# Reordering of the tail of sequences 2 and 3 on all four compute engines, with the waits on the shared MISC bank adjusted

A Trainium2 kernel in raw Bass, reviewed for correctness before it was run.

## The reference

~~~python
import numpy as np
import jax
import jax.numpy as jnp
def _softmax(x, axis=-1):
    return jax.nn.softmax(x, axis=axis)
def _gelu(x):
    return jax.nn.gelu(x, approximate=True)
def _silu(x):
    return jax.nn.silu(x)
def _sigmoid(x):
    return jax.nn.sigmoid(x)
def _layernorm(x, axis=-1, eps=1e-05):
    m = jnp.mean(x, axis=axis, keepdims=True)
    v = jnp.var(x, axis=axis, keepdims=True)
    return (x - m) / jnp.sqrt(v + eps)
def _scatter_add(tgt, idx, src, axis=0):
    return tgt.at[idx].add(src)
def _segment_sum(src, seg, n):
    return jax.ops.segment_sum(src, seg, n)
kernel_name = 'mk_seq_preln_d1_jaxref_r8_27410b'
def setup_inputs(seed: int=0):
    np.random.seed(seed)
    _w = jnp.asarray
    def _L0_attn_setup():
        import jax, jax.numpy as jnp
        import numpy as np
        D_MODEL = 256
        D_STATE = 128
        D_CONV = 4
        EXPAND = 2
        HEADDIM = 64
        D_INNER = EXPAND * D_MODEL
        NHEADS = D_INNER // HEADDIM
        CONV_DIM = D_INNER + 2 * D_STATE
        IN_PROJ = 2 * D_INNER + 2 * D_STATE + NHEADS
        INTER = 704
        EPS = 1e-06
        CHUNK = 128
        def rmsnorm(x, w, eps=EPS):
            var = jnp.mean(jnp.square(x), axis=-1, keepdims=True)
            return x * jax.lax.rsqrt(var + eps) * w
        def dw_causal_conv(x, w, b):
            xt = jnp.transpose(x, (0, 2, 1))
            xt = jnp.pad(xt, ((0, 0), (0, 0), (D_CONV - 1, 0)))
            y = jax.lax.conv_general_dilated(xt, w[:, None, :], window_strides=(1,), padding='VALID', feature_group_count=w.shape[0], dimension_numbers=('NCH', 'OIH', 'NCH'))
            y = y + b[None, :, None]
            return jnp.transpose(y, (0, 2, 1))
        def segsum(x):
            T = x.shape[-1]
            xx = jnp.broadcast_to(x[..., None], (*x.shape, T))
            xx = jnp.where(jnp.tril(jnp.ones((T, T), bool), -1), xx, 0.0)
            s = jnp.cumsum(xx, axis=-2)
            return jnp.where(jnp.tril(jnp.ones((T, T), bool), 0), s, -jnp.inf)
        def ssd(x, dt, A, Bm, Cm):
            b, l, h, p = x.shape
            n = Bm.shape[-1]
            c = l // CHUNK
            xr = x.reshape(b, c, CHUNK, h, p)
            dtr = dt.reshape(b, c, CHUNK, h)
            Br = Bm.reshape(b, c, CHUNK, n)
            Cr = Cm.reshape(b, c, CHUNK, n)
            dA = jnp.transpose(dtr * A, (0, 3, 1, 2))
            A_cum = jnp.cumsum(dA, axis=-1)
            L = jnp.exp(segsum(dA))
            xdt = xr * dtr[..., None]
            Y_diag = jnp.einsum('bcln,bcsn,bhcls,bcshp->bclhp', Cr, Br, L, xdt)
            decay_states = jnp.exp(A_cum[..., -1:] - A_cum)
            states = jnp.einsum('bcln,bhcl,bclhp->bchpn', Br, decay_states, xdt)
            A_last = A_cum[..., -1]
            decay_chunk = jnp.exp(segsum(jnp.pad(A_last, ((0, 0), (0, 0), (1, 0)))))
            states_cat = jnp.concatenate([jnp.zeros_like(states[:, :1]), states], axis=1)
            new_states = jnp.einsum('bhzc,bchpn->bzhpn', decay_chunk, states_cat)
            prev = new_states[:, :-1]
            state_decay = jnp.exp(A_cum)
            Y_off = jnp.einsum('bcln,bchpn,bhcl->bclhp', Cr, prev, state_decay)
            return (Y_diag + Y_off).reshape(b, l, h, p)
        key = jax.random.key(seed)
        ks = jax.random.split(key, 10)
        B, L = (2, 256)
        s = 0.02
        return {'hidden_states': jax.random.normal(ks[0], (B, L, D_MODEL), jnp.float32), 'norm1_w': jnp.ones((D_MODEL,), jnp.float32), 'in_proj_w': jax.random.normal(ks[1], (D_MODEL, IN_PROJ), jnp.float32) * s, 'conv_w': jax.random.normal(ks[2], (CONV_DIM, D_CONV), jnp.float32) * 0.1, 'conv_b': jnp.zeros((CONV_DIM,), jnp.float32), 'dt_bias': jax.random.uniform(ks[3], (NHEADS,), jnp.float32, -4.0, -1.0), 'A_log': jnp.log(jnp.arange(1, NHEADS + 1, dtype=jnp.float32)), 'D_param': jnp.ones((NHEADS,), jnp.float32), 'mixer_norm_w': jnp.ones((D_INNER,), jnp.float32), 'out_proj_w': jax.random.normal(ks[4], (D_INNER, D_MODEL), jnp.float32) * s, 'norm2_w': jnp.ones((D_MODEL,), jnp.float32), 'gate_w': jax.random.normal(ks[5], (D_MODEL, INTER), jnp.float32) * s, 'up_w': jax.random.normal(ks[6], (D_MODEL, INTER), jnp.float32) * s, 'down_w': jax.random.normal(ks[7], (INTER, D_MODEL), jnp.float32) * s}
    _L0_attn_in = _L0_attn_setup()
    def _L0_ffn_setup():
        import jax, jax.numpy as jnp
        import numpy as np
        E = 8
        TOP_K = 2
        D = 256
        M = 896
        B, S = (2, 256)
        key = jax.random.key(seed)
        kx, kg, k1, k2, k3 = jax.random.split(key, 5)
        x = jax.random.normal(kx, (B, S, D), dtype=jnp.float32)
        gate_w = jax.random.normal(kg, (D, E), dtype=jnp.float32) / np.sqrt(D)
        w1 = jax.random.normal(k1, (E, D, M), dtype=jnp.float32) / np.sqrt(D)
        w2 = jax.random.normal(k2, (E, M, D), dtype=jnp.float32) / np.sqrt(M)
        w3 = jax.random.normal(k3, (E, D, M), dtype=jnp.float32) / np.sqrt(D)
        return {'x': x, 'gate_w': gate_w, 'w1': w1, 'w2': w2, 'w3': w3}
    _L0_ffn_in = _L0_ffn_setup()
    _d = {'L0_attn_hidden_states': _L0_attn_in['hidden_states'], 'L0_attn_norm1_w': _L0_attn_in['norm1_w'], 'L0_attn_in_proj_w': _L0_attn_in['in_proj_w'], 'L0_attn_conv_w': _L0_attn_in['conv_w'], 'L0_attn_conv_b': _L0_attn_in['conv_b'], 'L0_attn_dt_bias': _L0_attn_in['dt_bias'], 'L0_attn_A_log': _L0_attn_in['A_log'], 'L0_attn_D_param': _L0_attn_in['D_param'], 'L0_attn_mixer_norm_w': _L0_attn_in['mixer_norm_w'], 'L0_attn_out_proj_w': _L0_attn_in['out_proj_w'], 'L0_attn_norm2_w': _L0_attn_in['norm2_w'], 'L0_attn_gate_w': _L0_attn_in['gate_w'], 'L0_attn_up_w': _L0_attn_in['up_w'], 'L0_attn_down_w': _L0_attn_in['down_w'], 'L0_ffn_gate_w': _L0_ffn_in['gate_w'], 'L0_ffn_w1': _L0_ffn_in['w1'], 'L0_ffn_w2': _L0_ffn_in['w2'], 'L0_ffn_w3': _L0_ffn_in['w3']}
    _x0 = _d['L0_attn_hidden_states']
    _d['L0_attn_hidden_states'] = jax.random.normal(jax.random.fold_in(jax.random.key(seed), 1), (4, 512, 256), dtype=_x0.dtype)
    del _x0
    return _d
def reference(L0_attn_hidden_states, L0_attn_norm1_w, L0_attn_in_proj_w, L0_attn_conv_w, L0_attn_conv_b, L0_attn_dt_bias, L0_attn_A_log, L0_attn_D_param, L0_attn_mixer_norm_w, L0_attn_out_proj_w, L0_attn_norm2_w, L0_attn_gate_w, L0_attn_up_w, L0_attn_down_w, L0_ffn_gate_w, L0_ffn_w1, L0_ffn_w2, L0_ffn_w3):
    def _L0_attn_ref(hidden_states, norm1_w, in_proj_w, conv_w, conv_b, dt_bias, A_log, D_param, mixer_norm_w, out_proj_w, norm2_w, gate_w, up_w, down_w):
        import jax, jax.numpy as jnp
        import numpy as np
        D_MODEL = 256
        D_STATE = 128
        D_CONV = 4
        EXPAND = 2
        HEADDIM = 64
        D_INNER = EXPAND * D_MODEL
        NHEADS = D_INNER // HEADDIM
        CONV_DIM = D_INNER + 2 * D_STATE
        IN_PROJ = 2 * D_INNER + 2 * D_STATE + NHEADS
        INTER = 704
        EPS = 1e-06
        CHUNK = 128
        def rmsnorm(x, w, eps=EPS):
            var = jnp.mean(jnp.square(x), axis=-1, keepdims=True)
            return x * jax.lax.rsqrt(var + eps) * w
        def dw_causal_conv(x, w, b):
            xt = jnp.transpose(x, (0, 2, 1))
            xt = jnp.pad(xt, ((0, 0), (0, 0), (D_CONV - 1, 0)))
            y = jax.lax.conv_general_dilated(xt, w[:, None, :], window_strides=(1,), padding='VALID', feature_group_count=w.shape[0], dimension_numbers=('NCH', 'OIH', 'NCH'))
            y = y + b[None, :, None]
            return jnp.transpose(y, (0, 2, 1))
        def segsum(x):
            T = x.shape[-1]
            xx = jnp.broadcast_to(x[..., None], (*x.shape, T))
            xx = jnp.where(jnp.tril(jnp.ones((T, T), bool), -1), xx, 0.0)
            s = jnp.cumsum(xx, axis=-2)
            return jnp.where(jnp.tril(jnp.ones((T, T), bool), 0), s, -jnp.inf)
        def ssd(x, dt, A, Bm, Cm):
            b, l, h, p = x.shape
            n = Bm.shape[-1]
            c = l // CHUNK
            xr = x.reshape(b, c, CHUNK, h, p)
            dtr = dt.reshape(b, c, CHUNK, h)
            Br = Bm.reshape(b, c, CHUNK, n)
            Cr = Cm.reshape(b, c, CHUNK, n)
            dA = jnp.transpose(dtr * A, (0, 3, 1, 2))
            A_cum = jnp.cumsum(dA, axis=-1)
            L = jnp.exp(segsum(dA))
            xdt = xr * dtr[..., None]
            Y_diag = jnp.einsum('bcln,bcsn,bhcls,bcshp->bclhp', Cr, Br, L, xdt)
            decay_states = jnp.exp(A_cum[..., -1:] - A_cum)
            states = jnp.einsum('bcln,bhcl,bclhp->bchpn', Br, decay_states, xdt)
            A_last = A_cum[..., -1]
            decay_chunk = jnp.exp(segsum(jnp.pad(A_last, ((0, 0), (0, 0), (1, 0)))))
            states_cat = jnp.concatenate([jnp.zeros_like(states[:, :1]), states], axis=1)
            new_states = jnp.einsum('bhzc,bchpn->bzhpn', decay_chunk, states_cat)
            prev = new_states[:, :-1]
            state_decay = jnp.exp(A_cum)
            Y_off = jnp.einsum('bcln,bchpn,bhcl->bclhp', Cr, prev, state_decay)
            return (Y_diag + Y_off).reshape(b, l, h, p)
        B, L, _ = hidden_states.shape
        res = hidden_states
        h = rmsnorm(hidden_states, norm1_w)
        zxbcdt = h @ in_proj_w
        z = zxbcdt[..., :D_INNER]
        xBC = zxbcdt[..., D_INNER:D_INNER + CONV_DIM]
        dt = jax.nn.softplus(zxbcdt[..., -NHEADS:] + dt_bias)
        xBC = jax.nn.silu(dw_causal_conv(xBC, conv_w, conv_b))
        xs = xBC[..., :D_INNER].reshape(B, L, NHEADS, HEADDIM)
        Bm = xBC[..., D_INNER:D_INNER + D_STATE]
        Cm = xBC[..., D_INNER + D_STATE:]
        A = -jnp.exp(A_log)
        y = ssd(xs, dt, A, Bm, Cm)
        y = y + D_param[None, None, :, None] * xs
        y = y.reshape(B, L, D_INNER)
        y = rmsnorm(y * jax.nn.silu(z), mixer_norm_w)
        h1 = res + y @ out_proj_w
        h2 = rmsnorm(h1, norm2_w)
        mlp = jax.nn.silu(h2 @ gate_w) * (h2 @ up_w) @ down_w
        return h1 + mlp
    def _L0_ffn_ref(x, gate_w, w1, w2, w3):
        import jax, jax.numpy as jnp
        import numpy as np
        E = 8
        TOP_K = 2
        D = 256
        M = 896
        B, S = (2, 256)
        b, s, d = x.shape
        x_flat = x.reshape(-1, d)
        router_logits = x_flat @ gate_w
        router_probs = jax.nn.softmax(router_logits, axis=-1)
        topk_w, topk_idx = jax.lax.top_k(router_probs, TOP_K)
        topk_w = topk_w / jnp.sum(topk_w, axis=-1, keepdims=True)
        idx_flat = topk_idx.reshape(-1)
        sort_idx = jnp.argsort(idx_flat)
        x_rep_sort = jnp.take(x_flat, sort_idx // TOP_K, axis=0)
        group_sizes = jnp.bincount(idx_flat, length=E).astype(jnp.int32)
        h = jax.lax.ragged_dot(x_rep_sort, w1, group_sizes)
        h = jax.nn.silu(h) * jax.lax.ragged_dot(x_rep_sort, w3, group_sizes)
        out_sort = jax.lax.ragged_dot(h, w2, group_sizes)
        inv_sort_idx = jnp.argsort(sort_idx)
        out_rep = jnp.take(out_sort, inv_sort_idx, axis=0).reshape(-1, TOP_K, d)
        out = jnp.einsum('tkd,tk->td', out_rep, topk_w)
        return out.reshape(b, s, d)
    x = L0_attn_hidden_states
    x = x + _L0_attn_ref(_layernorm(x, axis=-1), L0_attn_norm1_w, L0_attn_in_proj_w, L0_attn_conv_w, L0_attn_conv_b, L0_attn_dt_bias, L0_attn_A_log, L0_attn_D_param, L0_attn_mixer_norm_w, L0_attn_out_proj_w, L0_attn_norm2_w, L0_attn_gate_w, L0_attn_up_w, L0_attn_down_w)
    x = x + _L0_ffn_ref(_layernorm(x, axis=-1), L0_ffn_gate_w, L0_ffn_w1, L0_ffn_w2, L0_ffn_w3)
    return x
_drawn_inputs = setup_inputs
def setup_inputs(seed=0):
    import zlib
    import numpy as np
    out = dict(_drawn_inputs(seed))
    spreads = {'L0_attn_norm1_w': (1.0, 0.2),
     'L0_attn_conv_b': (0.0, 0.1),
     'L0_attn_D_param': (1.0, 0.2),
     'L0_attn_mixer_norm_w': (1.0, 0.2),
     'L0_attn_norm2_w': (1.0, 0.6)}
    factors = {'L0_attn_dt_bias': 8.0, 'L0_attn_A_log': 7.854}
    for name, (base, spread) in spreads.items():
        noise = np.random.default_rng([zlib.crc32(name.encode()), seed]).standard_normal(out[name].shape)
        drawn = base * np.exp(spread * noise) if base else spread * noise
        out[name] = jnp.asarray(drawn.astype(out[name].dtype))
    for name, factor in factors.items():
        out[name] = (out[name] * factor).astype(out[name].dtype)
    return out
~~~

## The kernel before

This version passed the check below.

Parts that the change does not touch are left out, as marked.

~~~python
from contextlib import ExitStack
import numpy as np
import concourse.bass as bass
from concourse import mybir
P = 128
SEQS, SEQ = 4, 512
TOKENS = SEQS * SEQ
CH = SEQ // P
D = 256
KD = D // P
INNER = 512
HEADS, HD = 8, 64
STATE = 128
CONV = INNER + 2 * STATE
CB = CONV // P
TAPS = 4
PROJ = 2 * INNER + 2 * STATE + HEADS
INTER = 704
JB = -(-INTER // P)
REST = INTER - (JB - 1) * P
assert 2 * REST == P
E, TOP = 8, 2
M = 896
MB = M // P
SQ = 32
WARM_START, WARM_LAST, WARM_ROWS = 5, 8, 4
HALF = M // 2
HR = P // 2
PURE, MIXED = TOKENS * TOP // P, E // 2
TILES = PURE + MIXED
MIX_AT = tuple(PURE - 13 + 4 * m for m in range(MIXED))
LIST = TOKENS // P
assert MIX_AT[0] > LIST and MIX_AT[-1] < TILES - 1
EXPERT = 2 * KD * M + MB * D
DW = D + E
EARLY = 2
assert EARLY == 2 and E % 2 == 0 and TILES % 2 == 0
LN_EPS, RMS_EPS = 1e-5, 1e-6
SERIES = 8
LEAST = -3.0e38
F32 = mybir.dt.float32
I32 = mybir.dt.int32
ALU = mybir.AluOpType
ACT = mybir.ActivationFunctionType
AX = mybir.AxisListType.X
C_ID, C_UPTO, C_AFTER, C_BEFORE, C_ONES = 0, P, 2 * P, 3 * P, 4 * P
C_RANK = 5 * P
C_FULL = C_RANK + E
C_OVER = C_FULL + LIST + 1
C_TILE = C_OVER + LIST
C_SINGLE = C_TILE + TILES
C_ROW = C_SINGLE + E
C_TOKEN = C_ROW + 1
C_POW = C_TOKEN + SEQS * CH
C_SLOT = C_POW + 4
C_MEAN = C_SLOT + P
C_EPS = C_MEAN + 1
N_CONST = C_EPS + 1
V_N1, V_MN, V_N2 = 0, KD, KD + 4
V_CW = V_N2 + KD
V_CB = V_CW + CB * TAPS
V_DTB = V_CB + CB
V_ALOG = V_DTB + HEADS
V_D = V_ALOG + HEADS
N_VEC = V_D + INNER // P
# ... lines 66 to 101 left out
def build(nc, hidden, vecs, consts, in_proj, out_proj, gate_w, up_w, down_w,
          router_w, w1, w2, w3, out):
    xn_rows = nc.dram_tensor("xn_rows", [TOKENS + P, DW], F32).ap()
    cum_rows = nc.dram_tensor("cum_rows", [SEQS * CH * HEADS, P], F32).ap()
    ctx = ExitStack()
    with ctx:
        def sem(name):
            return ctx.enter_context(nc.semaphore(name))
        COLS = 53200
        big = ctx.enter_context(nc.sbuf_tensor("big", [P, COLS], F32))
# ... lines 112 to 146 left out
        SOON = at[0] // EXPERT
# ... lines 148 to 237 left out
        ps = ctx.enter_context(nc.psum_tensor("ps", [P, 8 * 512], F32))
        def bank(k, n=1):
            return ps[:, k * 512:(k + n) * 512]
        STREAM = 3
        TAIL = 2
        TURN0, TURN1, DIAG, STATES, MISC = 3, 4, 5, 6, 7
        M_DT, M_CUM, M_LG = D, D + 3 * CH * HEADS, 2 * D - CH * E
        PROJ_AT, MLP_AT = (0, 6, 16, 41), (26, 51, 66, 81)
# ... lines 246 to 281 left out
        ALL = slice(0, CH)
        HALVES = (slice(0, CH // 2), slice(CH // 2, CH))
        RAW = (slice(0, 2), slice(2, 3), slice(3, 4))
        block = ctx.enter_context(nc.Block())
        @block.sync
        def _(sp):
# ... lines 288 to 358 left out
            store_xn(2)
            sp.wait_ge(o_taken, SEQS * CH)
            load_next(EARLY)
            store_x1(3)
# ... lines 363 to 390 left out
        def _(pe):
# ... lines 392 to 406 left out
            def dt_(n):
# ... lines 408 to 413 left out
                elif n > 1:
                    pe.wait_ge(o_taken, nth(n - 2, CH, 2))
                for t in range(CH):
                    to = M_DT + t * HEADS
# ... lines 418 to 421 left out
            def dec_(n):
                pe.wait_ge(dA_ready, n + 1)
                pe.wait_ge(dt_taken, n + 1)
                if n > 1:
                    pe.wait_ge(o_taken, nth(n - 2, CH, 3))
                for i, tri in enumerate((tri_after, tri_upto, ones)):
                    to = M_DT + i * CH * HEADS
# ... lines 429 to 455 left out
            def front(n, c):
                l = slice(c * P, (c + 1) * P)
                if c == 0:
                    pe.wait_ge(bt_taken, n + 1)
                    if 0 < n < SEQS - 1:
                        pe.wait_ge(hT0_taken, n + 2)
                elif c == 1 and n == 0:
                    pe.wait_ge(hT0_taken, 2)
                elif c == 2 and n > 0:
                    pe.wait_ge(h2T0_taken, n)
                else:
# ... lines 467 to 483 left out
            def off_(n, c):
# ... lines 485 to 489 left out
                last.then_inc(off_ps, 1)
            def diag(n, c):
                if n == 0 and c == 0:
                    pe.wait_ge(z_taken, 3)
                else:
# ... lines 495 to 502 left out
            def state_(n, c):
                if c > 0:
                    pe.wait_ge(off_scaled, nth(n, CH - 1, c - 1))
                elif n > 0:
                    pe.wait_ge(off_scaled, nth(n - 1, CH - 1, CH - 2))
                else:
# ... lines 509 to 511 left out
                mm(bank(STATES), bt[:, c, :], xdtd[:, c % 2, :], start=True, stop=True).then_inc(s_ps, 1)
            def sumsq(n, c):
                pe.wait_ge(folded, nth(n, CH, c))
                if c == 0 and n == 0:
                    pe.wait_ge(hT1_taken, 2)
                elif c == 0 and n < 2:
                    pe.wait_ge(h2T1_taken, n)
                elif c < 2 and n >= 2:
                    pe.wait_ge(xnT_taken, nth(n - 2, CH // 2, c))
                elif c == 3 and n < 2:
                    pe.wait_ge(hT1_taken, n + 3)
                elif n < 2 and c == 1 or n == 2 and c == 2:
                    pe.wait_ge(gm_ready, n + 2)
                else:
                    pe.wait_ge(mean_ready, nth(n, CH, c - 1))
                mm(bank(TURN1)[:, 0:1], junk_y[:, c % 2, 0:P], cst[:, C_MEAN:C_MEAN + 1], start=True, stop=True).then_inc(ssy_ps, 1)
            def out_(n, c):
                pe.wait_ge(y4_ready, nth(n, CH, c))
                if n == 0 and c == 0:
                    pe.wait_ge(wout_scaled, 1)
                else:
                    pe.wait_ge(o_taken, n * CH + c)
                if c == 0 and n < SEQS - 1:
                    pe.wait_ge(dec_taken, n + 2)
                elif c == 2 and n >= 2:
                    pe.wait_ge(lg_taken, n - 1)
                elif c == 3 and n < SEQS - 2:
                    pe.wait_ge(dt_taken, n + 3)
                for k in range(4):
                    last = mm(bank(MISC)[:, 0:D], yb[:, (n * CH + c) % 3, k * P:(k + 1) * P], wout[:, k, :], start=(k == 0), stop=(k == 3))
                last.then_inc(o_ps, 1)
            def h2T_(n):
                pe.wait_ge(h2_ready, n + 1)
                if n < SEQS - 1:
                    pe.wait_ge(xs_taken, nth(n + 1, CH, 1))
                else:
                    pe.wait_ge(xs_taken, SEQS * CH)
                pe.wait_ge(mean_ready, nth(n, CH, CH - 1))
                for k in range(KD):
                    for t in range(CH):
                        last = transposed(bank(TURN0 + k)[:, t * P:(t + 1) * P], h1[:, t, k * P:(k + 1) * P])
                    last.then_inc(h2T_ps, 1)
            def xnT_(n, part):
                pe.wait_ge(xn_ready, n + 1)
                if n < SEQS - 2 and part == 1:
                    pe.wait_ge(mean_ready, nth(n + 2, CH, 0))
                elif part == 0:
                    pe.wait_ge(h2T1_taken, n + 2)
                else:
                    pe.wait_ge(xnT_taken, nth(n, CH // 2, 0))
                for t in range(2):
                    for k in range(KD):
                        last = transposed(bank(TURN1)[:, (t * KD + k) * P:(t * KD + k + 1) * P], xn[:, part * 2 + t, k * P:(k + 1) * P])
                last.then_inc(xnT_ps, 1)
            def logits(n, part):
                pe.wait_ge(xnT_taken, nth(n, CH // 2, part))
                if n == 2 or n == 1 and part == 0:
                    pe.wait_ge(pos_taken, n)
                else:
                    pe.wait_ge(o_taken, nth(n + 2, CH, part))
                if n == 0 and part == 0:
                    pe.wait_ge(dec_taken, SEQS)
                    for k in range(KD):
                        mm(bank(MISC)[:, M_DT:M_DT + E], ones, wr[:, k, :], start=(k == 0), stop=(k == KD - 1))
                for t in range(2):
                    to = M_LG + (part * 2 + t) * E
                    for k in range(KD):
                        last = mm(bank(MISC)[:, to:to + E], xnT[:, t * KD + k, :], wr[:, k, :], start=(k == 0), stop=(k == KD - 1))
                if part == 1:
                    last.then_inc(lg_ps, 1)
            def positions(n, ts=ALL):
                pe.wait_ge(sel_ready, n + 1)
                if n < 2:
                    pe.wait_ge(o_taken, nth(3, CH, 3 * n))
                elif n == 2:
                    pe.wait_ge(lg_taken, 3)
                else:
                    pe.wait_ge(pos_taken, n)
                s = sel[:, ts, :].rearrange("p a b -> p (a b)")
                m = (ts.stop - ts.start) * E
                to = M_CUM + ts.start * E
                mm(bank(MISC)[:, to:to + m], tri_before, s, start=True, stop=True)
                mm(bank(MISC)[:, to + CH * E:to + CH * E + m], ones, s, start=True, stop=True).then_inc(pos_ps, 1)
            def raw_turn(part):
                ts = RAW[part]
                pe.wait_ge(down_taken, nth(SEQS - 1, CH, ts.stop - 1))
                pe.wait_ge(xnT_taken, (SEQS - 1) * (CH // 2) + part)
                for k in range(KD):
                    for t in range(ts.start, ts.stop):
                        last = transposed(bank(TURN0 + k)[:, t * P:(t + 1) * P], x[:, (SEQS - 1) * CH + t, k * P:(k + 1) * P])
                last.then_inc(xnT_ps, 1)
            def raw_logits(part):
                ts = RAW[part]
                if part == 0:
                    pe.wait_ge(wrc_ready, 1)
                pe.wait_ge(xnT_taken, (SEQS - 1) * (CH // 2) + 1 + part)
                for t in range(ts.start, ts.stop):
                    for k in range(KD):
# ... lines 610 to 612 left out
            def place_(n, t):
                pe.wait_ge(hot_placed, n + 1 if n < SEQS - 1 or t < CH // 2 else SEQS + 1)
                pe.wait_ge(hot_ready, n + 1)
                if n == 0 and t == 0:
                    pe.wait_ge(off_scaled, SEQS * (CH - 1))
                    mm(bank(STATES)[:, 0:P], ident[0:P - REST, :], hid[0:P - REST, JB - 1, 0:P], start=True, stop=False)
                for k in range(TOP):
                    last = mm(bank(STATES)[:, 0:P], hot_token[n][:, t * TOP + k, :], hot_slot[n][:, t * TOP + k, :],
                              start=False, stop=(n == SEQS - 1 and t == CH - 1 and k == TOP - 1))
                if n == SEQS - 1 and t == CH - 1:
                    last.then_inc(lists_ps, 1)
            def choose():
# ... lines 625 to 627 left out
                mm(bank(MISC)[:, 0:TILES], lists, chosen, start=True, stop=True).then_inc(recT_ps, 1)
            def mlp_gate(n, j):
                if j == 0:
                    pe.wait_ge(h2T0_taken, n + 1)
# ... lines 632 to 648 left out
                last.then_inc(gate_ps, 1)
            def mlp_up(n, j):
                if j > 0:
                    pe.wait_ge(gate_taken, nth(n, JB, j - 1))
# ... lines 653 to 658 left out
                last.then_inc(up_ps, 1)
            def mlp_down(n, t):
                if t == 0:
                    pe.wait_ge(up_taken, nth(n, JB, JB - 2))
# ... lines 663 to 752 left out
            mlp_up(0, 0)
            mlp_gate(0, 1)
            mlp_up(0, 1)
            mlp_gate(0, 2)
            off_(1, 2)
            diag(1, 2)
            mlp_up(0, 2)
            state_(1, 2)
            front(1, 3)
            mlp_gate(0, 3)
            bg_(2)
            out_(1, 1)
            sumsq(1, 1)
            mlp_up(0, 3)
            out_(1, 2)
            mlp_gate(0, 4)
            sumsq(1, 2)
            mlp_up(0, 4)
            off_(1, 3)
            hT_(3)
            mlp_gate(0, 5)
            diag(1, 3)
            mlp_down(0, 0)
            mlp_down(0, 1)
            front(2, 0)
            dt_(3)
            mlp_down(0, 2)
            front(2, 1)
            state_(2, 0)
            diag(2, 0)
            xbc_(3, 0)
            mlp_down(0, 3)
            out_(1, 3)
            sumsq(1, 3)
            xbc_(3, 1)
            dec_(3)
# ... lines 789 to 793 left out
            xbc_(3, 5)
            diag(2, 1)
            z_(3, 0)
            z_(3, 1)
            z_(3, 2)
            mlp_gate(1, 0)
            state_(2, 1)
            front(2, 2)
            xnT_(0, 0)
            z_(3, 3)
            off_(2, 2)
            mlp_up(1, 0)
            out_(2, 0)
            sumsq(2, 0)
            mlp_gate(1, 1)
            diag(2, 2)
            mlp_up(1, 1)
            logits(0, 0)
            mlp_gate(1, 2)
            state_(2, 2)
            xnT_(0, 1)
            out_(2, 1)
            sumsq(2, 1)
            mlp_up(1, 2)
            mlp_gate(1, 3)
            front(2, 3)
            mlp_up(1, 3)
            off_(2, 3)
            bg_(3)
            diag(2, 3)
            front(3, 0)
            logits(0, 1)
            mlp_gate(1, 4)
            mlp_up(1, 4)
            mlp_gate(1, 5)
            out_(2, 2)
            sumsq(2, 2)
            mlp_down(1, 0)
            front(3, 1)
            mlp_down(1, 1)
            mlp_down(1, 2)
            mlp_down(1, 3)
            diag(3, 0)
            sumsq(2, 3)
            out_(2, 3)
            diag(3, 1)
            state_(3, 0)
            h2T_(2)
            off_(3, 1)
            mlp_gate(2, 0)
            mlp_up(2, 0)
            xnT_(1, 0)
            out_(3, 0)
            sumsq(3, 0)
            state_(3, 1)
            front(3, 2)
            positions(0)
            mlp_gate(2, 1)
            mlp_up(2, 1)
            off_(3, 2)
            diag(3, 2)
            mlp_gate(2, 2)
            mlp_up(2, 2)
            logits(1, 0)
            xnT_(1, 1)
            mlp_gate(2, 3)
            mlp_up(2, 3)
            state_(3, 2)
            front(3, 3)
            mlp_gate(2, 4)
            mlp_up(2, 4)
            mlp_gate(2, 5)
            off_(3, 3)
            out_(3, 1)
            sumsq(3, 1)
            mlp_down(2, 0)
            diag(3, 3)
            mlp_down(2, 1)
            logits(1, 1)
            mlp_down(2, 2)
            out_(3, 2)
            sumsq(3, 2)
            mlp_down(2, 3)
            sumsq(3, 3)
            out_(3, 3)
            keep_warm(DIAG, WARM_LAST)
            h2T_(3)
            positions(1)
            xnT_(2, 0)
            mlp_gate(3, 0)
            mlp_up(3, 0)
            mlp_gate(3, 1)
            mlp_up(3, 1)
            mlp_gate(3, 2)
            logits(2, 0)
            xnT_(2, 1)
            mlp_up(3, 2)
            logits(2, 1)
            mlp_gate(3, 3)
            mlp_up(3, 3)
            mlp_gate(3, 4)
            mlp_up(3, 4)
            mlp_gate(3, 5)
            positions(2)
            mlp_down(3, 0)
            mlp_down(3, 1)
            mlp_down(3, 2)
            raw_turn(0)
            mlp_down(3, 3)
            raw_turn(1)
            raw_logits(0)
            raw_turn(2)
            raw_logits(1)
            raw_logits(2)
            place_(0, 0)
# ... lines 909 to 955 left out
            def down(i, half, e, first=False):
                if not (isinstance(i, int) and i == TILES - 1):
                    pe.wait_ge(hT_turned, i + 1)
                if not first:
                    pe.wait_ge(yd_taken, i)
                for j in range(MB):
                    if isinstance(i, int) and i == TILES - 1 and j % 2 == 0:
                        pe.wait_ge(eT0_taken if j % 4 == 0 else eT1_taken, j // 4 + 1)
                    last = mm(bank(7)[:, 0:D], hTs[:, half, j * P:(j + 1) * P], expert_cols(e, 2 * KD * M + j * D, D),
# ... lines 965 to 1031 left out
        def _(act):
            A = nc.scalar.activation
# ... lines 1034 to 1065 left out
            def bt_copy(n):
                act.wait_ge(bg_ps, n + 1)
                A(bt.rearrange("p a b -> p (a b)"), bank(TURN0), ACT.Copy).then_inc(bt_taken, 1)
            def x_D(n, c):
                act.wait_ge(xc_ready, nth(n, CB, 3))
                if n * CH + c >= 2:
# ... lines 1072 to 1078 left out
            def z_silu(n, t):
                act.wait_ge(z_ps, nth(n, CH, t))
                A(sz[n % 2][:, t, :], bank(z_bank(n, t)), ACT.Silu).then_inc(z_taken, 1)
            def xnT_copy(n, part):
                act.wait_ge(xnT_ps, nth(n, CH // 2, part))
                A(xnT.rearrange("p k n -> p (k n)"), bank(TURN1), ACT.Copy).then_inc(xnT_taken, 1)
            def logits_copy(n):
                act.wait_ge(lg_ps, n + 1)
                if n == 0:
                    A(wsum, bank(MISC)[:, M_DT:M_DT + E], ACT.Copy, scale=-1.0 / D)
                A(lg.rearrange("p a b -> p (a b)"), bank(MISC)[:, M_LG:M_LG + CH * E], ACT.Copy).then_inc(lg_taken, 1)
            def square_y(n, c):
                act.wait_ge(y4_ready, nth(n, CH, c))
                if n * CH + c >= 2:
                    act.wait_ge(ssy_ps, n * CH + c - 1)
                A(junk_y[:, c % 2, :], yb[:, (n * CH + c) % 3, :], ACT.Square).then_inc(square_ready, 1)
            def mean_y(n, c):
# ... lines 1096 to 1098 left out
                A(vy[:, c:c + 1], bank(TURN1)[:, 0:1], ACT.Identity, bias=cst[:, C_EPS:C_EPS + 1]).then_inc(mean_ready, 1)
            def square_h(n, c):
                act.wait_ge(o_taken, nth(n, CH, c))
                if n + c > 0:
                    act.wait_ge(ssh_ready, n * CH + c)
# ... lines 1104 to 1107 left out
            def gate(n, j):
# ... lines 1109 to 1112 left out
                A(sg[dst, j % 2, :], bank(gate_bank(n, j))[src, :], ACT.Silu).then_inc(gate_taken, 1)
            def raw_copy(part):
                ts = RAW[part]
                q = slice(ts.start * P, ts.stop * P)
                act.wait_ge(xnT_ps, (SEQS - 1) * (CH // 2) + 1 + part)
                A(h2T[:, :, q], bank(TURN0, 2).rearrange("p (k n) -> p k n", k=KD)[:, :, q], ACT.Copy).then_inc(xnT_taken, 1)
            def lists_copy():
# ... lines 1120 to 1224 left out
            conv_silu(2, 5)
            square_y(1, 1)
            x_D(1, 2)
            front(1, 3)
            bt_copy(2)
            mean_y(1, 1)
            decay(2, 1)
            square_y(1, 2)
            gate(0, 3)
            square_h(1, 0)
            square_h(1, 1)
            mean_y(1, 2)
            decay(2, 2)
            gate(0, 4)
            x_D(1, 3)
            gate(0, 5)
            square_h(1, 2)
            hT0(3)
            decay(2, 3)
            front(2, 0)
            square_y(1, 3)
            dt_e(3)
            head_decay(2)
            x_D(2, 0)
            tap(3, 0)
            front(2, 1)
            mean_y(1, 3)
            tap(3, 1)
            square_h(1, 3)
            tap(3, 2)
            tap(3, 3)
# ... lines 1256 to 1261 left out
            z_silu(3, 1)
            square_y(2, 0)
            conv_silu(3, 1)
            conv_silu(3, 2)
            z_silu(3, 2)
            conv_silu(3, 3)
            conv_silu(3, 4)
            x_D(2, 1)
            front(2, 2)
            conv_silu(3, 5)
            x_D(2, 2)
            z_silu(3, 3)
            gate(1, 0)
            xnT_copy(0, 0)
            mean_y(2, 0)
            decay(3, 0)
            square_y(2, 1)
            decay(3, 1)
            gate(1, 1)
            gate(1, 2)
            xnT_copy(0, 1)
            mean_y(2, 1)
            decay(3, 2)
            front(2, 3)
            gate(1, 3)
            x_D(2, 3)
            bt_copy(3)
            gate(1, 4)
            front(3, 0)
            x_D(3, 0)
            square_y(2, 2)
            logits_copy(0)
            gate(1, 5)
            mean_y(2, 2)
            square_h(2, 0)
            front(3, 1)
            square_h(2, 1)
            square_h(2, 2)
            square_y(2, 3)
            mean_y(2, 3)
            square_h(2, 3)
            x_D(3, 1)
            decay(3, 3)
            head_decay(3)
            h2T0(2)
            square_y(3, 0)
            xnT_copy(1, 0)
            mean_y(3, 0)
            square_y(3, 1)
            gate(2, 0)
            front(3, 2)
            x_D(3, 2)
            route_exp(0)
            gate(2, 1)
            gate(2, 2)
            front(3, 3)
            gate(2, 3)
            gate(2, 4)
            xnT_copy(1, 1)
            square_h(3, 0)
            gate(2, 5)
            mean_y(3, 1)
            x_D(3, 3)
            logits_copy(1)
            square_y(3, 2)
            square_h(3, 1)
            square_y(3, 3)
            mean_y(3, 2)
            mean_y(3, 3)
            square_h(3, 2)
            square_h(3, 3)
            h2T0(3)
            gate(3, 0)
            gate(3, 1)
            route_exp(1)
            xnT_copy(2, 0)
            xnT_copy(2, 1)
            gate(3, 2)
            logits_copy(2)
            gate(3, 3)
            gate(3, 4)
            gate(3, 5)
            route_exp(2)
            raw_copy(0)
            raw_copy(1)
            raw_copy(2)
            route_exp(3)
            lists_copy()
            def xT_copy(i):
                act.wait_ge(xT_ps, i + 1)
                A(xT.rearrange("p k n -> p (k n)"), bank(6)[:, 0:D], ACT.Copy).then_inc(xT_taken, 1)
            def tile(i, prev, nxt):
                act.wait_ge(a_ps, i + 1)
                if prev:
                    act.wait_ge(b_taken, i)
                A(sa, bank(0, 2).rearrange("p (a b) -> p a b", a=2)[:, :, 0:HALF], ACT.Silu).then_inc(a_taken, 1)
# ... lines 1358 to 1369 left out
        def _(v):
            V = nc.vector
# ... lines 1372 to 1440 left out
            def over_head(a, n=HD):
                return a.unsqueeze(2).to_broadcast([P, HEADS, n])
            def apart(n, c, part):
                v.wait_ge(cums_taken, n + 1)
                v.wait_ge(cum_in[c], 16 * (n + 1))
# ... lines 1446 to 1482 left out
            def state(n, c):
# ... lines 1484 to 1486 left out
                else:
                    v.wait_ge(s_step, nth(n, CH - 2, c - 1))
                    V.tensor_tensor(st, st, bank(STATES), ALU.add).then_inc(s_taken, 1)
            def h1_(n, c):
                xt = x[:, n * CH + c, :]
                V.tensor_scalar(ab, xt, mv[n][:, c, 0:1], rs[n][:, c:c + 1], ALU.subtract, ALU.mult).then_inc(a_step, 1)
                v.wait_ge(a_step, nth(n, CH, c))
                v.wait_ge(o_ps, nth(n, CH, c))
                v.wait_ge(ry_ready, nth(n, CH, c))
                V.scalar_tensor_tensor(h1[:, c, :], bank(MISC)[:, 0:D], ry[:, c:c + 1], ab, ALU.mult, ALU.add).then_inc(o_taken, 1)
                v.wait_ge(o_taken, nth(n, CH, c))
                V.tensor_tensor(xt, xt, h1[:, c, :], ALU.add).then_inc(xh_ready, 1)
            def h2(n):
                v.wait_ge(rh_ready, n + 1)
                v.wait_ge(xh_ready, nth(n, CH, CH - 1))
                for t in range(CH):
                    last = V.tensor_scalar(h1[:, t, :], h1[:, t, :], rh[:, t:t + 1], None, ALU.mult)
                last.then_inc(h2_ready, 1)
            def h2T1(n):
                v.wait_ge(h2T_ps, nth(n, 2, 1))
                V.tensor_scalar(h2T[:, 1, :], bank(TURN1), vec[:, V_N2 + 1:V_N2 + 2], None, ALU.mult).then_inc(h2T1_taken, 1)
            def hidden_(n, j):
# ... lines 1509 to 1512 left out
                else:
                    q = slice(P - REST, P)
                    V.tensor_tensor(hid[q, j, :], sg[q, j % 2, :], bank(up_bank(n, j))[q, :], ALU.mult).then_inc(up_taken, 1)
            def xn_(n, ts=ALL, seq=None):
                v.wait_ge(ln2_r, n + 1)
                seq = n if seq is None else seq
# ... lines 1519 to 1530 left out
            def centred():
                v.wait_ge(lg_taken, 1)
                V.tensor_tensor(wrc, wr, wsum.unsqueeze(1).to_broadcast([P, KD, E]), ALU.add).then_inc(wrc_ready, 1)
            def pick(p, most, o, m, ts):
# ... lines 1535 to 1537 left out
                top_.then(V.tensor_tensor(o, rsc[:, ts, :], over_e(m, ts), ALU.is_equal))
            def route_pick(n):
                l = lg if n < SEQS - 1 else raw_lg()
                top_.start(n)
                if n < SEQS - 1:
                    v.wait_ge(lg_taken, n + 1)
                else:
                    v.wait_ge(lg_ps, n + len(RAW))
                top_.then(V.tensor_reduce(rmx, l, AX, ALU.max))
                pick(l, rmx, picked[n][:, :, 0, :], rm1, ALL)
            def route_next(n):
                l = lg if n < SEQS - 1 else raw_lg()
                o1, o2 = (picked[n][:, :, k, :] for k in range(TOP))
# ... lines 1551 to 1557 left out
            def route_weigh(n):
# ... lines 1559 to 1563 left out
                else:
# ... lines 1565 to 1567 left out
                    V.tensor_tensor(rd, rd, rs2, ALU.mult).then_inc(route_d, 1)
            def route_rec(n):
                v.wait_ge(route_e, n + 1)
                weigh_.start(n)
# ... lines 1572 to 1594 left out
            def route_place(n):
                m = CH * TOP
                firsts = cst[:, C_FULL:C_FULL + LIST + 1].unsqueeze(1).to_broadcast([P, m, LIST + 1])
                v.wait_ge(o_taken, SEQS * CH)
                hot_.start(n)
                hot_.then(V.tensor_tensor(upto_q, entries(slotf[n]).unsqueeze(2).to_broadcast([P, m, LIST + 1]), firsts, ALU.is_ge))
# ... lines 1601 to 1639 left out
            def table_mixed():
# ... lines 1641 to 1677 left out
                last.then_inc(mixed_ready, 1)
            def add_mlp(n, t):
                xt = x[:, n * CH + t, :]
                v.wait_ge(down_ps, nth(n, CH, t))
# ... lines 1682 to 1789 left out
            state(1, 2)
            h1_(1, 0)
            y_(1, 2)
            masked_G(2)
            h1_(1, 1)
            hidden_(0, 2)
            apart(2, 2, 1)
# ... lines 1797 to 1805 left out
            y_(1, 3)
            h1_(1, 2)
            add_mlp(0, 0)
            add_mlp(0, 1)
            scores(2, 1)
            scores(2, 2)
# ... lines 1812 to 1815 left out
            conv_taps(3, 0)
            add_mlp(0, 2)
            h1_(1, 3)
            add_mlp(0, 3)
            ln2_stats(0)
            conv_taps(3, 1)
            h2(1)
            conv_taps(3, 2)
            conv_taps(3, 3)
            h2T1(1)
            conv_taps(3, 4)
            conv_taps(3, 5)
            xn_(0)
            scores(2, 3)
            off(2, 1)
# ... lines 1831 to 1833 left out
            y_(2, 1)
            h1_(2, 0)
            apart(3, 0, 1)
            apart(3, 1, 0)
            apart(3, 1, 1)
            off(2, 2)
            apart(3, 2, 0)
            apart(3, 2, 1)
            apart(3, 3, 0)
            hidden_(1, 1)
            y_(2, 2)
            state(2, 2)
            hidden_(1, 2)
            hidden_(1, 3)
            h1_(2, 1)
            apart(3, 3, 1)
            masked_G(3)
            scores(3, 0)
            hidden_(1, 4)
            hidden_(1, 5)
            scores(3, 1)
            route_pick(0)
            centred()
            off(2, 3)
            y_(2, 3)
            h1_(2, 2)
            add_mlp(1, 0)
            add_mlp(1, 1)
            add_mlp(1, 2)
            route_next(0)
            add_mlp(1, 3)
            ln2_stats(1)
            y_(3, 0)
            h1_(2, 3)
            xn_(1)
            h2(2)
            state(3, 0)
            h2T1(2)
            scores(3, 2)
            off(3, 1)
            y_(3, 1)
            h1_(3, 0)
            state(3, 1)
            scores(3, 3)
            hidden_(2, 0)
            route_weigh(0)
            hidden_(2, 1)
            route_slots(0)
            off(3, 2)
            hidden_(2, 2)
            state(3, 2)
            hidden_(2, 3)
            hidden_(2, 4)
            hidden_(2, 5)
            y_(3, 2)
            off(3, 3)
            y_(3, 3)
            h1_(3, 1)
            add_mlp(2, 0)
            route_pick(1)
            h1_(3, 2)
            route_rec(0)
            add_mlp(2, 1)
            add_mlp(2, 2)
            add_mlp(2, 3)
            ln2_stats(2)
            h1_(3, 3)
            route_next(1)
            h2(3)
            xn_(2)
            h2T1(3)
            route_place(0)
            route_block(0)
            route_weigh(1)
            route_slots(1)
            route_place(1)
            slots(0)
            hidden_(3, 0)
            slots(1)
            hidden_(3, 1)
            route_list(0)
            route_rec(1)
            route_block(1)
            route_list(1)
            hidden_(3, 2)
            hidden_(3, 3)
            route_pick(2)
            route_next(2)
            hidden_(3, 4)
            hidden_(3, 5)
            route_weigh(2)
            route_slots(2)
            route_place(2)
            route_block(2)
            route_rec(2)
            slots(2)
            route_list(2)
            add_mlp(3, 0)
            add_mlp(3, 1)
            add_mlp(3, 2)
            ln2_stats(3, HALVES[0], 3)
            add_mlp(3, 3)
            ln2_stats(3, HALVES[1], 4, 1)
            xn_(3, HALVES[0], 3)
            route_pick(3)
            route_next(3)
            route_weigh(3)
            xn_(4, HALVES[1], 3)
            route_slots(3)
            route_rec(3)
            route_place(3)
            route_block(3)
# ... lines 1946 to 1973 left out
            def tile(i, half, prev, second=False, pair=None):
# ... lines 1975 to 1978 left out
                V.tensor_tensor(ha.rearrange("p a b -> p (a b)").rearrange("p (a b) -> p a b", a=2), sa,
                                bank(2, 2).rearrange("p (a b) -> p a b", a=2)[:, :, 0:HALF], ALU.mult).then_inc(b_taken, 1)
                if isinstance(i, int) and i == TILES - 1:
                    weigh(i - 1, 1 - half)
                    for k in range(2):
# ... lines 1984 to 2002 left out
        def _(g):
            G = nc.gpsimd
# ... lines 2005 to 2042 left out
            def scale_y(n, c):
                g.wait_ge(mean_ready, nth(n, CH, c))
                G.tensor_tensor(ry[:, c:c + 1], vy[:, c:c + 1], half[:, 0:1], ALU.pow).then_inc(ry_ready, 1)
            def scale_h(n):
                g.wait_ge(ssh_ready, nth(n, CH, CH - 1))
                G.tensor_scalar(vh, ssh, 1.0 / D, RMS_EPS, ALU.mult, ALU.add).then_inc(pool_vh, 1)
# ... lines 2049 to 2083 left out
            scale_y(0, 3)
            scale_h(0)
            fold(1, 0)
            scaled_x(1, 2)
# ... lines 2088 to 2099 left out
            decayed_x(2, 0)
            fold(1, 3)
            scaled_x(2, 1)
            scale_y(1, 3)
            ln2_scale(0)
            scale_h(1)
            decayed_x(2, 1)
            fold(2, 0)
            scaled_x(2, 2)
            decayed_x(2, 2)
            plus_x_D(2, 1)
            scale_y(2, 0)
            fold(2, 1)
            plus_x_D(2, 2)
            scale_y(2, 1)
            scaled_x(2, 3)
            scaled_x(3, 0)
            fold(2, 2)
            plus_x_D(2, 3)
            scale_y(2, 2)
            decayed_x(3, 0)
            scaled_x(3, 1)
            fold(2, 3)
            scale_y(2, 3)
            ln2_scale(1)
            scale_h(2)
            decayed_x(3, 1)
            fold(3, 0)
            plus_x_D(3, 1)
            scale_y(3, 0)
            scaled_x(3, 2)
            decayed_x(3, 2)
            fold(3, 1)
            scaled_x(3, 3)
            plus_x_D(3, 2)
            plus_x_D(3, 3)
            scale_y(3, 1)
            fold(3, 2)
            fold(3, 3)
            scale_y(3, 2)
            scale_y(3, 3)
            ln2_scale(2)
            scale_h(3)
            ln2_scale(3, HALVES[0])
            ln2_scale(4, HALVES[1])
            g.wait_ge(xn_out, 16 * SEQS)
            g.wait_ge(x1_out, 16 * SEQS)
            g.wait_ge(pads_out, 32)
            g.wait_ge(wide_out, 32)
            def gather(i, odd):
                at_half = gidx[:, odd:odd + 1]
                G.tensor_copy(at_half, ids[:, bass.ds(i, 1)]).then_inc(gidx_ready, 1)
                g.wait_ge(gidx_ready, i + 1)
                pass_wait(4)
                G.indirect_dma_start(xg[:, odd, :], None, xn_rows, bass.IndirectOffsetOnAxis(ap=at_half, axis=0)).then_inc(xg_in[odd], 16)
            def add_rows(i, half, first=False):
                at_half = sidx[:, half:half + 1]
                G.tensor_copy(at_half, ids[:, bass.ds(i, 1)]).then_inc(sidx_ready, 1)
                g.wait_ge(sidx_ready, i + 1)
                g.wait_ge(yd_taken, i + 1)
                if not first:
                    g.wait_ge(y_added, 16 * i)
                pass_wait(6)
                G.indirect_dma_start(out, bass.IndirectOffsetOnAxis(ap=at_half, axis=0), ys[:, half, :], None,
                                     compute_op=ALU.add, bounds_check=TOKENS + P - 1, oob_is_err=True).then_inc(y_added, 16)
            def add_mixed(m):
                i = MIX_AT[m]
# ... lines 2167 to 2219 left out
_VECTORS = ("L0_attn_norm1_w", "L0_attn_mixer_norm_w", "L0_attn_norm2_w")
def kernel(**inputs):
# ... lines 2222 to 2243 left out
    args = [nc.dram_tensor(k, v.shape, mybir.dt.from_np(v.dtype), kind="ExternalInput").ap() for k, v in arrays.items()]
    out = nc.dram_tensor("out_rows", (TOKENS + P, D), F32, kind="ExternalOutput").ap()
# ... lines 2246 to 2249 left out
~~~

## The change

The change shortens the critical path through the last output projections and the second norm of sequences 2 and 3. `out_(2, 3)`, `out_(3, 2)`, `out_(3, 3)` and the `h1_`/`h2`/`h2T` steps that consume them are issued earlier, while routing work (`route_pick`, `route_next`, `route_rec`, `logits(1, 1)`) is issued later. Because `logits(1, 1)` now follows every output projection, `out_(3, 2)` no longer waits for `lg_taken`, and `logits(1, 1)` instead waits until `o_taken` shows all sixteen projections consumed. ScalarE and GpSimd are reordered to match, with `scale_h` ahead of `ln2_scale`.

~~~diff
--- before.py
+++ after.py
@@ -532,10 +532,10 @@
                 else:
                     pe.wait_ge(o_taken, n * CH + c)
                 if c == 0 and n < SEQS - 1:
                     pe.wait_ge(dec_taken, n + 2)
-                elif c == 2 and n >= 2:
-                    pe.wait_ge(lg_taken, n - 1)
+                elif c == 2 and n == 2:
+                    pe.wait_ge(lg_taken, 1)
                 elif c == 3 and n < SEQS - 2:
                     pe.wait_ge(dt_taken, n + 3)
                 for k in range(4):
                     last = mm(bank(MISC)[:, 0:D], yb[:, (n * CH + c) % 3, k * P:(k + 1) * P], wout[:, k, :], start=(k == 0), stop=(k == 3))
@@ -567,9 +567,9 @@
                 pe.wait_ge(xnT_taken, nth(n, CH // 2, part))
                 if n == 2 or n == 1 and part == 0:
                     pe.wait_ge(pos_taken, n)
                 else:
-                    pe.wait_ge(o_taken, nth(n + 2, CH, part))
+                    pe.wait_ge(o_taken, nth(n + 2, CH, part if n == 0 else CH - 1))
                 if n == 0 and part == 0:
                     pe.wait_ge(dec_taken, SEQS)
                     for k in range(KD):
                         mm(bank(MISC)[:, M_DT:M_DT + E], ones, wr[:, k, :], start=(k == 0), stop=(k == KD - 1))
@@ -831,15 +831,15 @@
             mlp_down(1, 0)
             front(3, 1)
             mlp_down(1, 1)
             mlp_down(1, 2)
+            out_(2, 3)
+            sumsq(2, 3)
             mlp_down(1, 3)
             diag(3, 0)
-            sumsq(2, 3)
-            out_(2, 3)
-            diag(3, 1)
             state_(3, 0)
             h2T_(2)
+            diag(3, 1)
             off_(3, 1)
             mlp_gate(2, 0)
             mlp_up(2, 0)
             xnT_(1, 0)
@@ -865,24 +865,24 @@
             mlp_gate(2, 5)
             off_(3, 3)
             out_(3, 1)
             sumsq(3, 1)
+            diag(3, 3)
             mlp_down(2, 0)
-            diag(3, 3)
             mlp_down(2, 1)
+            sumsq(3, 2)
+            out_(3, 2)
+            sumsq(3, 3)
+            mlp_down(2, 2)
+            out_(3, 3)
+            mlp_down(2, 3)
             logits(1, 1)
-            mlp_down(2, 2)
-            out_(3, 2)
-            sumsq(3, 2)
-            mlp_down(2, 3)
-            sumsq(3, 3)
-            out_(3, 3)
             keep_warm(DIAG, WARM_LAST)
             h2T_(3)
+            mlp_gate(3, 0)
+            mlp_up(3, 0)
             positions(1)
             xnT_(2, 0)
-            mlp_gate(3, 0)
-            mlp_up(3, 0)
             mlp_gate(3, 1)
             mlp_up(3, 1)
             mlp_gate(3, 2)
             logits(2, 0)
@@ -1295,10 +1295,10 @@
             mean_y(2, 2)
             square_h(2, 0)
             front(3, 1)
             square_h(2, 1)
+            square_y(2, 3)
             square_h(2, 2)
-            square_y(2, 3)
             mean_y(2, 3)
             square_h(2, 3)
             x_D(3, 1)
             decay(3, 3)
@@ -1314,23 +1314,23 @@
             route_exp(0)
             gate(2, 1)
             gate(2, 2)
             front(3, 3)
+            x_D(3, 3)
             gate(2, 3)
             gate(2, 4)
             xnT_copy(1, 1)
             square_h(3, 0)
             gate(2, 5)
             mean_y(3, 1)
-            x_D(3, 3)
-            logits_copy(1)
             square_y(3, 2)
             square_h(3, 1)
             square_y(3, 3)
             mean_y(3, 2)
+            square_h(3, 2)
             mean_y(3, 3)
-            square_h(3, 2)
             square_h(3, 3)
+            logits_copy(1)
             h2T0(3)
             gate(3, 0)
             gate(3, 1)
             route_exp(1)
@@ -1859,17 +1859,17 @@
             h1_(2, 2)
             add_mlp(1, 0)
             add_mlp(1, 1)
             add_mlp(1, 2)
-            route_next(0)
+            h1_(2, 3)
             add_mlp(1, 3)
             ln2_stats(1)
+            h2(2)
             y_(3, 0)
-            h1_(2, 3)
-            xn_(1)
-            h2(2)
             state(3, 0)
             h2T1(2)
+            xn_(1)
+            route_next(0)
             scores(3, 2)
             off(3, 1)
             y_(3, 1)
             h1_(3, 0)
@@ -1889,20 +1889,20 @@
             off(3, 3)
             y_(3, 3)
             h1_(3, 1)
             add_mlp(2, 0)
-            route_pick(1)
             h1_(3, 2)
-            route_rec(0)
-            add_mlp(2, 1)
+            h1_(3, 3)
             add_mlp(2, 2)
+            h2(3)
             add_mlp(2, 3)
             ln2_stats(2)
-            h1_(3, 3)
+            route_pick(1)
+            h2T1(3)
+            xn_(2)
             route_next(1)
-            h2(3)
-            xn_(2)
-            h2T1(3)
+            add_mlp(2, 1)
+            route_rec(0)
             route_place(0)
             route_block(0)
             route_weigh(1)
             route_slots(1)
@@ -2120,10 +2120,10 @@
             decayed_x(3, 0)
             scaled_x(3, 1)
             fold(2, 3)
             scale_y(2, 3)
+            scale_h(2)
             ln2_scale(1)
-            scale_h(2)
             decayed_x(3, 1)
             fold(3, 0)
             plus_x_D(3, 1)
             scale_y(3, 0)
@@ -2137,10 +2137,10 @@
             fold(3, 2)
             fold(3, 3)
             scale_y(3, 2)
             scale_y(3, 3)
+            scale_h(3)
             ln2_scale(2)
-            scale_h(3)
             ln2_scale(3, HALVES[0])
             ln2_scale(4, HALVES[1])
             g.wait_ge(xn_out, 16 * SEQS)
             g.wait_ge(x1_out, 16 * SEQS)
~~~

## The check

The check is the build for the chip, then a run in the instruction-level simulator with its race detector on. The run must end, and the outputs must be finite and agree with the reference within bounds. The ways it can end:

A. it passes
B. a data race: two accesses to the same memory (SBUF, PSUM or DRAM) that nothing orders, a PSUM bank conflict among them
C. a semaphore race: a wait that different increments can meet, or an increment or clear that is not ordered with a wait and can change what the wait sees
D. deadlock or hang: instructions wait on each other for ever, whether the build finds the cycle, the simulator stops, or the run times out
E. NaN or inf turns up in an output or on the way
F. wrong values: finite, but they differ from the reference by more than the check allows
G. a read of memory that was never written or still holds another tile's data, or an access out of bounds
H. the build refuses the kernel: no space, an operand or instruction that the hardware rules do not allow, or a check of the builder such as low-precision accumulation
I. the chip stops the program with an error

## The review, before the run

The queues are in order, so each moved call is checked for what it waits on and what it leaves behind it. `nth(n, k, i)` is taken as `n*k + i + 1`. Several bodies are not shown, and inferences about them are marked.

**MISC bank.** `out_` writes columns 0:256, and `M_CUM` starts at 352. `M_LG` starts at 480, so the data regions are disjoint.
- `out_(3, 2)` loses its `lg_taken` wait, but ScalarE now reads logits only after `logits(1, 1)`.
- `logits(1, 1)` waits `o_taken >= nth(3, CH, 3) = 16`, so all `h1_` reads of the bank are over. `logits_copy(1)` therefore meets neither a PE write nor a VectorE read.
- The half from `logits(1, 0)` is a closed group. Later `start=True` matmuls clear its bits but not its data, as before the change.
- `positions(1)` needs `sel_ready` 2, which comes after `route_pick(1)` and its `lg_taken` 2. This is safe.

**Sequence 2 tail.** `out_(2, 3)` needs `o_taken` 11, from `h1_(2, 2)`, which VectorE runs earlier. `sumsq(2, 3)` needs `folded` 12 and `mean_ready` 11.
- `square_y(2, 3)` now precedes `square_h(2, 2)`. `mean_y(2, 3)` still precedes `square_h(2, 3)`, so `ry_ready` 12 arrives for `h1_(2, 3)`.
- `scale_h(2)` before `ln2_scale(1)` matches `h2(2)` before `xn_(1)`.
- `diag(3, 1)` after `h2T_(2)` needs `y_(3, 0)`, which VectorE issues before `h2T1(2)`. No cycle is found.

**TURN1 bank.** `sumsq(3, 3)` waits `mean_ready` 15, and `mean_y(3, 2)` needs nothing later. `h2T_(3)` waits `mean_ready` 16. This is safe.

**Sequence 3 outputs.** `out_(3, 2)` and `out_(3, 3)` wait `o_taken` 14 and 15, from `h1_(3, 1)` and `h1_(3, 2)`. `x_D(3, 3)` moves ahead of `gate(2, 3)`. Its buffer's previous user is index 13, which is consumed by earlier work.

**Residual adds of sequence 2: the least trusted place.** VectorE's order is now:

`add_mlp(2, 0)`, `h1_(3, 2)`, `h1_(3, 3)`, `add_mlp(2, 2)`, `h2(3)`, `add_mlp(2, 3)`, `ln2_stats(2)`, `route_pick(1)`, `h2T1(3)`, `xn_(2)`, `route_next(1)`, `add_mlp(2, 1)`.

The add for tile 1 now sits behind both the statistics and the normalisation that read that tile of `x`. `ln2_stats(2)` and `xn_(2)` are called with default arguments, so they cover all four tiles. Only sequence 3 is split into halves.

Each `add_mlp` contributes one count to `down_taken`. `raw_turn` confirms this by waiting `nth(SEQS - 1, CH, ts.stop - 1)` on it before reading `x`. Eight counts come from sequences 0 and 1. Tiles 0, 2 and 3 bring the count to 11.

The body of `ln2_stats` is hidden, but it reads what the instruction just before it wrote. The Trainium skill's VectorE page says that the drain does not make a same-engine read-after-write safe. This kernel waits on its own semaphores everywhere for that, as in `v.wait_ge(o_taken, nth(n, CH, c))` in `h1_`. If `ln2_stats(2)` covers tile 3 by a wait on `down_taken`, that wait is for `nth(2, CH, 3) = 12`.

The twelfth count comes from `add_mlp(2, 1)`, behind that wait in the same in-order queue. VectorE stops there for ever. `h2T1(3)` is behind it too, so PE starves in sequence 3's MLP. GpSimd stops at `ln2_scale(2)`.

If `ln2_stats` had no such wait, tile 1 of sequence 2 would be normalised without its MLP term, and the values would be wrong. Reuse of the down bank is also suspect: a PE wait for count 10 would be met by `add_mlp(2, 2)` while tile 1 is unread. No order of hidden lines makes this placement correct.

**Other routing moves.** `route_rec(0)` still precedes `route_weigh(1)`, and the `top_` chain keeps pick, next, pick, next. Shapes, dtypes and numerics are untouched.

Chances: A 2%, B 3%, C 1%, D 88%, E 1%, F 4%, G 0.5%, H 0.3%, I 0.2%.

Forecast: D

## The result

The version deadlocked.

~~~text
DeadlockException: Deadlock detected!
simulate(): machine quiescent with 16 timeline(s) still parked — deadlock:
  core 0 I-126: parked on SemWait { wait: SyncWait { sync_type: semaphore, id: 182, ant_name: Some("down_taken"), wait_mode: sem_ge_imm, wait_value: Some(12), wait_reg: None }, receive_overhead_ns: 0 }
  core 0 I-1355: parked on SemWait { wait: SyncWait { sync_type: semaphore, id: 173, ant_name: Some("h2_ready"), wait_mode: sem_ge_imm, wait_value: Some(4), wait_reg: None }, receive_overhead_ns: 12 }
  core 0 I-5505: parked on SemWait { wait: SyncWait { sync_type: semaphore, id: 174, ant_name: Some("h2T_ps"), wait_mode: sem_ge_imm, wait_value: Some(7), wait_reg: None }, receive_overhead_ns: 8 }
  core 0 I-5507: parked on DeviceAcquire { device: Engine { engine: Activation, component: WAIT_STAGE }, role: OTHER, parts: DeviceParts { mask: 65535, mode: 0 } }
  core 0 I-5509: parked on DeviceAcquire { device: Engine { engine: Activation, component: WAIT_STAGE }, role: OTHER, parts: DeviceParts { mask: 65535, mode: 0 } }
  core 0 I-5511: parked on DeviceAcquire { device: Engine { engine: Activation, component: WAIT_STAGE }, role: OTHER, parts: DeviceParts { mask: 65535, mode: 0 } }
  core 0 I-5513: parked on DeviceAcquire { device: Engine { engine: Activation, component: WAIT_STAGE }, role: OTHER, parts: DeviceParts { mask: 65535, mode: 0 } }
  core 0 I-5515: parked on DeviceAcquire { device: Engine { engine: Activation, component: WAIT_STAGE }, role: OTHER, parts: DeviceParts { mask: 65535, mode: 0 } }
  core 0 I-5517: parked on DeviceAcquire { device: Engine { engine: Activation, component: WAIT_STAGE }, role: OTHER, parts: DeviceParts { mask: 65535, mode: 0 } }
  core 0 I-6681: parked on SemWait { wait: SyncWait { sync_type: semaphore, id: 182, ant_name: Some("down_taken"), wait_mode: sem_ge_imm, wait_value: Some(11), wait_reg: None }, receive_overhead_ns: 7 }
  core 0 I-6683: parked on DeviceAcquire { device: Engine { engine: DVE, component: WAIT_STAGE }, role: OTHER, parts: DeviceParts { mask: 65535, mode: 0 } }
  core 0 I-7623: parked on SemWait { wait: SyncWait { sync_type: semaphore, id: 183, ant_name: Some("ln2_var"), wait_mode: sem_ge_imm, wait_value: Some(3), wait_reg: None }, receive_overhead_ns: 35 }
  core 0 I-7625: parked on DeviceAcquire { device: Engine { engine: Pool, component: WAIT_STAGE }, role: OTHER, parts: DeviceParts { mask: 65535, mode: 0 } }
  core 0 I-7627: parked on DeviceAcquire { device: Engine { engine: Pool, component: WAIT_STAGE }, role: OTHER, parts: DeviceParts { mask: 65535, mode: 0 } }
[cut]
~~~

## The repair

A later version passed the same check. Against the failing version:

~~~diff
--- before.py
+++ after.py
@@ -1885,29 +1885,29 @@
             hidden_(2, 3)
             hidden_(2, 4)
             hidden_(2, 5)
             y_(3, 2)
             off(3, 3)
             y_(3, 3)
             h1_(3, 1)
             add_mlp(2, 0)
             h1_(3, 2)
+            add_mlp(2, 1)
+            route_rec(0)
             h1_(3, 3)
             add_mlp(2, 2)
             h2(3)
             add_mlp(2, 3)
             ln2_stats(2)
             route_pick(1)
             h2T1(3)
             xn_(2)
             route_next(1)
-            add_mlp(2, 1)
-            route_rec(0)
             route_place(0)
             route_block(0)
             route_weigh(1)
             route_slots(1)
             route_place(1)
             slots(0)
             hidden_(3, 0)
             slots(1)
             hidden_(3, 1)
~~~

## Which parts matter

Each of these was run through the same check:

- only the part of the repair at lines 1894 to 1894 (from `h1_(3, 3)`) of the failing version: failed with a data race ("PsumBankConflict: PSUM bank conflict (core 0): DVE READ(ps) and the earlier PE WRITE(ps) both use PSUM bank 0, partitions 0-31, and nothing orders them: the earlier instruction is PE instruction #745 and engine DVE is only synchronized with PE instructions through #743. Two engines may not access one 2048-byte PSUM bank within the same 32-partition quadrant at the same time, reads included and whether or not their bytes overlap (here partitions 0-127 on PE and 0-127 on DVE): the bank is one single-ported RAM per partition and the hardware does not arbitr")
- only the part of the repair at lines 1903 to 1904 (from `add_mlp(2, 1)`) of the failing version: deadlocked, as before

## Why

The fault is in VectorE's call order. The failing version runs `add_mlp(2, 0)`, `h1_(3, 2)`, `h1_(3, 3)`, `add_mlp(2, 2)`, `h2(3)`, `add_mlp(2, 3)`, `ln2_stats(2)`, and only after `route_next(1)` does it run `add_mlp(2, 1)`. The calls count on `down_taken` by position, so passing one over leaves the count one short for the calls after it.

The parked VectorE instruction wants `down_taken` at 11. With `nth(n, k, i)` as `n*k + i + 1`, 11 is `nth(2, CH, 2)`, the count that belongs to tile 2 of sequence 2. Taking one increment per `add_mlp`, sequences 0 and 1 give 8, tile 0 gives 9, and tile 2's own add gives 10.

The wait must lie in `add_mlp(2, 2)`, though most of that body is left out. PE is parked on `h2_ready` at 4, so `h2(3)` has not finished. The bodies of `h1_` and `h2` are printed and wait on no `down_taken`. The wait must also follow tile 2's own increment, because the earlier version entered this call with the count at 10 and passed.

In code order the waiter is `add_mlp(2, 2)`, and the holder is `add_mlp(2, 1)`, further down the same in-order queue. The first waits for the count that the second was to supply. Every call that could still raise the count, `add_mlp(2, 3)` included, is behind the waiter, so VectorE never moves.

The other parked engines follow from that:
- PE is at `h2T_(3)`, whose first line is `pe.wait_ge(h2_ready, n + 1)`. It is already past `mlp_down(2, 3)` and `logits(1, 1)`, so neither of those is the holder.
- ScalarE waits for `h2T_ps` at 7, which fits `h2T0(3)`.
- GpSimd waits for `ln2_var` at 3, which fits `ln2_scale(2)`. `ln2_stats(2)` was never reached.
- The remaining waiter, on `down_taken` at 12, also needs the missing count. It fits a store on the sync queue whose lines are left out.

The repair inserts `add_mlp(2, 1)` and `route_rec(0)` before `h1_(3, 3)` and deletes them after `route_next(1)`. The insertion cures the deadlock. Tile 1 gives 10, tile 2 gives 11, and each wait meets its own count. It also puts the add of tile 1 before `ln2_stats(2)` and `xn_(2)`. `xn_` takes all four tiles by default, and `ln2_stats`, whose definition is left out, appears to as well, so this is a true cure.

The runs of parts agree. With the deletion alone, `add_mlp(2, 1)` is gone altogether, and the deadlock remains. With the insertion alone, the call is made twice, and the run fails on a PSUM bank conflict in bank 0.

That version differs from the passing one only by the two leftover calls, so they cause the race. The natural reading is that the second `add_mlp(2, 1)` reads its down bank after PE has begun to write it again. An extra count on `down_taken`, meeting a later wait early, is not excluded.

Everything else in the change stays in the passing version and so does not bring about the failure by itself: the waits on the MISC bank, the PE and ScalarE orders, VectorE's moves other than those of `add_mlp(2, 1)` and `route_rec(0)`, and `scale_h` ahead of `ln2_scale`. `route_rec(0)` moves with the add. Its printed lines name `route_e` and `weigh_` and not `down_taken`, so moving `add_mlp(2, 1)` alone should suffice (not run).

## On a chip

It would hang a chip too. The Trainium skill's PSUM page says VectorE's queue is strict FIFO, and its page on debugging hangs names an unsatisfiable semaphore wait as a cause of a kernel hang. The missing increment sits behind its own waiter, so no timing can release it.

## The review in hindsight

The letter and the cause were right. The deciding step was to write out VectorE's new order and see that "The add for tile 1 now sits behind both the statistics and the normalisation that read that tile of `x`", then to look for the missing count behind a waiter in the same queue.

The place was three calls late. The review let the count run on: "Tiles 0, 2 and 3 bring the count to 11", with the stop in `ln2_stats(2)` at 12. The run shows a wait for 11, and `add_mlp(2, 3)` was never reached. For the same reason PE stopped at `h2T_(3)`, not "in sequence 3's MLP".

Most of the body of `add_mlp` is left out, so this could not be read directly. The printed idiom did point there. `h1_` increments `o_taken` and at once waits `nth(n, CH, c)` on it before reading its own result. `add_mlp` opens with a wait on `nth(n, CH, t)`. Applying the same self-wait to `add_mlp(2, 2)` gives a count of 10 against a wait for 11.

## What to carry to other kernels

When calls that increment a shared counting semaphore are reordered, check whether any wait takes its value from the call's index. Such calls must run in index order: where a call waits for its own count, skipping an earlier one leaves it waiting for a count its own increment cannot reach, and elsewhere another call's increment can meet a wait before the work it stands for is done. For each moved call, list the waits that include its increment and confirm that none stands before it in the same queue. A move is both an insertion and a deletion: here the deletion alone still deadlocked, and the insertion alone ended in a PSUM bank conflict.
